# A change to a kernel

A Trainium2 kernel in raw Bass. Each change is traced through the code before it is run; then its result is given, and at the end why.

## The inputs

From the reference program:

~~~python
kernel_name = 'mk_flamingo_gated_d1_seqx_r4_1cbab5'
~~~

The reference program's inputs, by name, type and shape:

~~~text
x: float32 [2, 1024, 256]
ctx_1024: float32 [2, 64, 256]
g_xattn: float32 [1]
g_ffn: float32 [1]
L0_xattn_Wq: float32 [256, 1024]
L0_xattn_Wk: float32 [256, 1024]
L0_xattn_Wv: float32 [256, 1024]
L0_xattn_Wo: float32 [1024, 256]
L0_xattn_bo: float32 [256]
L0_ffn_gate_w: float32 [256, 8]
L0_ffn_w1: float32 [8, 256, 1024]
L0_ffn_b1: float32 [8, 1024]
L0_ffn_w2: float32 [8, 1024, 256]
L0_ffn_b2: float32 [8, 256]
~~~

## The kernel

This version passes the check below. Parts that the changes do not touch are left out, as marked.

~~~python
import concourse.bass as bass
from concourse import mybir
from contextlib import ExitStack
def gated_cross_attention_moe_kernel(nc, x, xT, ctx_tokens, g_xattn, g_ffn, Wq, Wk, Wv, Wo, bo,
                                     gate_w, w1, b1, w2, b2, out):
    f32 = mybir.dt.float32
    f32r = mybir.dt.float32r
    u32 = mybir.dt.uint32
    i32 = mybir.dt.int32
    ALU = mybir.AluOpType
    ACT = mybir.ActivationFunctionType
    AX = mybir.AxisListType.X
    ds = bass.ds
    P = 128
    B, M, D = ctx_tokens.shape
    S = out.shape[0] // B
# ... lines 17 to 19 left out
    E, _, F = w1.shape
    TOP = 2
    NT = B * S // P
    TB = S // P
    KD = D // P
    NP = HD // P
    NF = F // P
    HM = H * M
    CH = 512
    NCH = S // CH
    BANK = 512
    NQ = B * TOP
    SCALE = DH ** -0.5
    EPS = 1e-5
    LEAD, LAG = 2, 3
    assert 2 * DH == P and 2 * M == P and B * M == P and TOP == 2 and NCH == 2 and KD == 2
    def x_block(b, t0, t1):
        first = next(n for n, (part, u0, u1) in enumerate(_X_BLOCKS) if part == b and u0 <= t0 and t1 <= u1)
# ... lines 38 to 40 left out
    out_rows = out.rearrange("(b p t) d -> p b t d", b=B, t=TB)
# ... lines 42 to 48 left out
        (cursor if at is None else at)[0] = offset + (size + 31) // 32 * 32
# ... lines 50 to 77 left out
    idx = place("idx", [P, B, E], u32)
    idxf = place("idxf", [P, TOP])
    hot = place("hot", [P, TOP, E])
    share = place("share", [P, TOP])
    mix = place("mix", [P, TOP + 1, E])
    b1T = place("b1T", [P, E, NF])
    b2T = place("b2T", [P, E, KD])
    b1m = place("b1m", [P, TOP, NF, E])
# ... lines 86 to 88 left out
    b1sel = place("b1sel", [P, B, TOP, NF])
    b2sel = place("b2sel", [P, B, KD])
    swt = place("swt", [P, NQ])
# ... lines 92 to 102 left out
    kT_sb = place("kT_sb", [P, NP, B, M], at=first)
    vT_sb = place("vT_sb", [P, NP, B, M], at=first)
# ... lines 105 to 116 left out
    stage_w2 = [place("stage_w2_0", [P, NF, D], at=first2)]
    w1_hi = place("w1_hi", [P, KD, F], f32r, at=first2)
    w1_lo = place("w1_lo", [P, KD, F], f32r, at=first2)
    w2_hi = [place("w2_hi_0", [P, NF, D], f32r, at=first2)]
    w2_lo = [place("w2_lo_0", [P, NF, D], f32r, at=first2)]
# ... lines 122 to 136 left out
    a_hi = place("a_hi", [P, KD, B * HM], f32r, at=second)
    a_lo = place("a_lo", [P, KD, B * HM], f32r, at=second)
    vw = place("vw", [P, B * NP, 2 * D], f32r, at=second)
# ... lines 140 to 154 left out
    stage_w2.append(place("stage_w2_1", [P, NF, D], at=second2))
# ... lines 156 to 160 left out
    w2_hi.append(place("w2_hi_1", [P, NF, D], f32r, at=second2))
    w2_lo.append(place("w2_lo_1", [P, NF, D], f32r, at=second2))
# ... lines 163 to 174 left out
    with stack:
        ps = stack.enter_context(nc.psum_tensor("ps", [P, 8, BANK], f32))
        def sem(name):
            return stack.enter_context(nc.semaphore(name))
        ld_ctx, ld_wo = (sem("ld_" + n) for n in ("ctx", "wo"))
        ld_wv = [sem(f"ld_wv_{i}") for i in range(2)]
        ld_wq = [sem(f"ld_wq_{i}") for i in range(2)]
        ld_wk = [sem(f"ld_wk_{i}") for i in range(2)]
        ld_x = [sem(f"ld_x_{i}") for i in range(4)]
        ld_g, ld_bo, ld_gate, ld_b12 = sem("ld_g"), sem("ld_bo"), sem("ld_gate"), sem("ld_b12")
        ld_b2 = sem("ld_b2")
        mixT_done, mixT_ready, b2_done, b2_added = (sem(n) for n in ("mixT_done", "mixT_ready", "b2_done", "b2_added"))
        tile_done, tile_ready = sem("tile_done"), sem("tile_ready")
        ident_ready, zeros_ready, rows_ready = sem("ident_ready"), sem("zeros_ready"), sem("rows_ready")
        warm_ready, guess_ready = sem("warm_ready"), sem("guess_ready")
        bias_done = sem("bias_done")
        tanh_done, tg_spread, tg_ready = sem("tanh_done"), sem("tg_spread"), sem("tg_ready")
        grp_done, grp_act, grp_dve = sem("grp_done"), sem("grp_act"), sem("grp_dve")
        grp_hi = sem("grp_hi")
        stats_done, ln_step, pool_step = sem("stats_done"), sem("ln_step"), sem("pool_step")
        ln_ready, xc_ready = sem("ln_ready"), sem("xc_ready")
        xn_ready, xT_done, xhi_ready, xlo_ready = (
            sem(n) for n in ("xn_ready", "xT_done", "xhi_ready", "xlo_ready"))
        scores_done, head_done, max_done, sub_done, exp_done, sum_done, recip_done, mul_done = (
            sem(n) for n in ("scores_done", "head_done", "max_done", "sub_done", "exp_done", "sum_done",
                             "recip_done", "mul_done"))
        pT_done, phi_ready, plo_ready, out_done, x1_done = (
            sem(n) for n in ("pT_done", "phi_ready", "plo_ready", "out_done", "x1_done"))
        y_ready, yT_done, yhi_ready, ylo_ready = (
            sem(n) for n in ("y_ready", "yT_done", "yhi_ready", "ylo_ready"))
        rep_ready, logits_done, idx_ready, gap_ready, gap_done, sel_ready = (
            sem(n) for n in ("rep_ready", "logits_done", "idx_ready", "gap_ready", "gap_done", "sel_ready"))
        stat_out, stat_in, xT_raw, xT_ready = (sem(n) for n in ("stat_out", "stat_in", "xT_raw", "xT_ready"))
        y_rstd, x_rstd, xn_by_dve, w1_first = sem("y_rstd"), sem("x_rstd"), sem("xn_by_dve"), sem("w1_first")
        staged_w1 = [sem("staged_w1_0"), sem("staged_w1_1")]
        staged_half = [sem("staged_half_0"), sem("staged_half_1")]
        staged_w2 = [sem("staged_w2_0"), sem("staged_w2_1")]
        w_hi_done, w_lo_done = sem("w_hi_done"), sem("w_lo_done")
        h_done, gelu_done, hhi_ready, hlo_ready, w2_done = (
            sem(n) for n in ("h_done", "gelu_done", "hhi_ready", "hlo_ready", "w2_done"))
        prod_done, snap_done, csum_done = (sem(n) for n in ("prod_done", "snap_done", "csum_done"))
        sum_ready, wx_hi_done, wx_lo_done = (sem(n) for n in ("sum_ready", "wx_hi_done", "wx_lo_done"))
        w2x_hi_done, w2x_lo_done, hhi_by_act = (sem(n) for n in ("w2x_hi_done", "w2x_lo_done", "hhi_by_act"))
        t_raw, t_hi_done, t_lo_done = (sem(n) for n in ("t_raw", "t_hi_done", "t_lo_done"))
        FREE_BANKS, FREE_GELS, FREE_SPLITS = 2, 4, 4
        PIECES0 = 4
        Y_AT = {5: 8, 6: 9, 7: 10, 8: 15}
        Y_BETWEEN = {4: 11, 5: 12, 6: 13, 7: 14}
        MEANS_AT, PICK_AT, SHARES_AT = 8, 10, 11
        LOGITS = [2, 7]
# ... lines 225 to 232 stand in the diff
        N0 = NCH * NF
        TURN, FINAL = UNITS, 2 * UNITS
        ALPHA, BETA, DELTA, SPARE = 4, 5, 6, 7
        A11, A12, A22, S1, S2, S3, S4 = range(NB)
        T1, T3, T2, T4 = range(4)
        C11, C22, C12, C21 = range(4)
        WX_ORDER = [A22, A11, A12, S1, S3, S2, S4]
# ... lines 240 to 244 left out
        def batch_of(g):
            return expert_of(g) // TOP
        def chunk_of(b, col):
            return col if b == 0 else NCH - 1 - col
        def columns(b, col):
            return ds((b * NCH + chunk_of(b, col)) * CH, CH)
# ... lines 251 to 273 left out
        def sum_is_through(eng, b, c):
            if b == 0:
                eng.wait_ge(w2_done, FREE_SPLITS + h_of(TURN - 1, (C21, C12)[c]) + 1)
            else:
                eng.wait_ge(w2_done, FREE_SPLITS + h_of(LAST, 0) + 2)
                eng.wait_ge(oTT_done, TB // 2)
        oT0_ready, oT1_ready, oTT_done, x2_done, stored = (
            sem(n) for n in ("oT0_ready", "oT1_ready", "oTT_done", "x2_done", "stored"))
# ... lines 282 to 299 left out
        def a_part(w, i):
            half, ct, odd = i // 4, i // 2 % 2, i % 2
            return w[:, ct, :].rearrange("p (b u m x) -> p u m b x", b=B, u=4, x=M)[:, 2 * half + odd, :, :, :]
# ... lines 303 to 305 left out
        STEPS = list(range(-LEAD, NT + LAG))
# ... lines 307 to 320 left out
        def active(t):
            return 0 <= t < NT
# ... lines 323 to 327 left out
        def _(sp):
# ... lines 329 to 360 left out
            for q in range(NQ):
                b, slot, stage = q // TOP, q % TOP, stage_of(q)
                if q < TOP:
                    sp.wait_ge(*((x1_done, 1) if slot == 0 else (scores_done, NT)))
                elif q == TOP:
# ... lines 366 to 368 left out
                sp.wait_ge(idx_ready, b + 1)
# ... lines 370 to 388 left out
            sp.dma_start(out_rows[:, B - 1, T_END - TB:T_END - TB + 2, :], xt[:, T_END:T_END + 2, :]).then_inc(stored, 16)
            for t in range(T_END + 2, NT):
                sp.wait_ge(tile_ready, t - T_END)
                sp.dma_start(out_rows[:, B - 1, t - TB:t - TB + 1, :], xt[:, t:t + 1, :]).then_inc(stored, 16)
            sp.wait_ge(stored, 16 * (NT // 2 + 1))
        @block.gpsimd
        def _(pool):
# ... lines 396 to 404 left out
            def link(ins):
                pn[0] += 1
                ins.then_inc(pool_step, 1)
                pool.wait_ge(pool_step, pn[0])
            def newton(t0, t1, rstd, var, guess):
# ... lines 410 to 413 left out
                link(ts(v, var[:, t0:t1], -0.5, None, ALU.mult))
                for _ in range(3):
                    link(tt(u, v, r, ALU.mult))
                    link(tt(u, u, r, ALU.mult))
                    link(ts(u, u, 1.5, None, ALU.add))
                    link(tt(r, u, r, ALU.mult))
            def y_rstds(i):
                newton(*Y_PARTS[i], rstd2, ve_y, len(X_PARTS) + i + 1)
                pool.sem_inc(y_rstd, 1)
            def step(s, par):
# ... lines 424 to 426 left out
                if active(t) and t < XT0 and t != X_BY_DVE:
# ... lines 428 to 435 left out
                if active(t):
# ... lines 437 to 443 left out
                if active(s + LEAD) and s + LEAD >= XT0:
                    x_scaled(s + LEAD)
                if s == 1:
                    newton(*X_PARTS[1], rstd1, ve_x, 2)
                    pool.sem_inc(x_rstd, 1)
                if s == 4:
                    newton(*X_PARTS[2], rstd1, ve_x, 3)
                    pool.sem_inc(x_rstd, 1)
# ... lines 452 to 462 left out
            pool.wait_ge(sel_ready, 1)
# ... lines 464 to 473 left out
        def _(act):
# ... lines 475 to 484 left out
            def route(b):
                act.wait_ge(gap_ready, b + 1)
                nc.scalar.activation(gap[:, 1:2], gap[:, 0:1], ACT.Tanh, scale=0.5 / S).then_inc(gap_done, 1)
# ... lines 488 to 491 left out
            def w2_high(half):
                rows = slice(half * NF // 2, (half + 1) * NF // 2)
                act.wait_ge(staged_w2[0], 16)
                act.wait_ge(sel_ready, 1)
                nc.scalar.activation(w2_hi[0][:, rows, :], stage_w2[0][:, rows, :], ACT.Copy,
                                     scale=swt[:, 0:1]).then_inc(w_hi_done, 1)
# ... lines 498 to 501 left out
            def group(kind, i):
# ... lines 503 to 509 left out
                if kind == "A":
                    act.wait_ge(grp_done, n + 1)
                    nc.scalar.activation(a_part(a_hi, i), bank.rearrange("p (m b x) -> p m b x", m=4, b=B),
# ... lines 513 to 552 left out
            def step(s, par):
                t = s - 2
                if active(t):
# ... lines 556 to 565 left out
                if active(t) and t >= 2:
# ... lines 567 to 571 left out
                if active(t) and t >= 2:
# ... lines 573 to 583 left out
                if s == NT + 1:
                    w2_high(0)
# ... lines 586 to 588 left out
                if active(s) and s != 1:
# ... lines 590 to 593 left out
            def finish(b, c):
                sum_is_through(act, b, c)
                if b == 0 and c == NCH - 1:
                    act.wait_ge(t_lo_done, 4 * B)
                nc.scalar.activation(oT[:, 0, c * CH:(c + 1) * CH], ps[:, 2 * c, :], ACT.Identity,
                                     bias=b2sel[:, b, 0:1]).then_inc(oT0_ready, 1)
            act.sem_inc(gelu_done, FREE_BANKS)
# ... lines 601 to 606 left out
            def block_high(q, i):
                blk, slot, stage = WX_ORDER[i], q % TOP, stage_of(q)
# ... lines 609 to 611 left out
                if q == NQ - 1:
                    act.wait_ge(prod_done, products(TURN, 0))
                nc.scalar.activation(wx_hi[slot][:, blk, :], raw_block(stage_w1[stage], blk),
                                     ACT.Copy).then_inc(wx_hi_done, 1)
            def rows_high(q, part):
                slot, stage, rows = q % TOP, stage_of(q), slice((1 - part) * UNITS, (2 - part) * UNITS)
                act.wait_ge(staged_w2[stage], 16 if q == 1 else 16 * q)
                act.wait_ge(w2_done, FREE_SPLITS + NCH * NF * (q - 1))
                nc.scalar.activation(w2_hi[slot][:, rows, :], stage_w2[stage][:, rows, :], ACT.Copy,
                                     scale=swt[:, q:q + 1]).then_inc(w2x_hi_done, 1)
            def differences_high(b, i):
                n = T_ORDER[i]
                act.wait_ge(t_raw, 8 * b + T_STEP[n])
                if b > 0:
# ... lines 626 to 633 stand in the diff
                    route(1)
                if n == 8:
                    rows_high(1, 0)
                if n == 9:
                    block_high(1, RAW)
                if n == 10:
                    block_high(1, RAW + 1)
# ... lines 641 to 645 left out
                    differences_high(0, 2 * (n - 12) + 1)
                if n == 14:
                    rows_high(1, 1)
            for n in range(N0):
                act.wait_ge(h_done, n + 1)
                act.wait_ge(hlo_ready, n + 1)
                h_bank = EARLY_BANK[n] if n < 3 else 4 + n % 2
# ... lines 653 to 658 stand in the diff
                if n == NF - 1:
                    for f in BETWEEN:
                        if f in Y_BETWEEN:
                            y_high_1(Y_BETWEEN[f])
                        if f - BETWEEN[0] < RAW:
                            block_high(1, f - BETWEEN[0])
            act.wait_ge(sel_ready, B)
            def snapshot(g, k, bank):
                act.wait_ge(prod_done, products(g, (1, 3, 4)[k]))
                nc.scalar.activation(snap[k][:, :], ps[:, bank, :], ACT.Copy).then_inc(snap_done, 1)
            def gelu(g, i):
                n, f = h_of(g, i), piece_of(g, i)[0]
                if i == C21:
                    act.wait_ge(prod_done, products(g, NB))
                    src = ps[:, ALPHA, :]
                else:
                    act.wait_ge(csum_done, 3 * g + (C11, C22, C12).index(i) + 1)
                    src = snap[{C11: 0, C22: 2, C12: 1}[i]][:, :]
                act.wait_ge(hlo_ready, n + 1)
                nc.scalar.activation(gel[:, n % 4, :], src, ACT.Gelu,
                                     bias=b1sel[:, batch_of(g), expert_of(g) % TOP, f:f + 1],
                                     scale=1.0 if i in (C11, C12) else -1.0).then_inc(gelu_done, 1)
            def unit(g):
# ... lines 682 to 691 left out
                if g == TURN + 1:
                    block_high(q + 1, 0)
                    block_high(q + 1, 1)
                if g == TURN + 2:
                    rows_high(q + 1, 0)
                if g == TURN + 3:
# ... lines 698 to 711 left out
                if g == TURN - 1:
                    differences_high(1, 0)
                    differences_high(1, 1)
                if g == TURN:
                    finish(0, 1)
                if g == TURN + 1:
                    block_high(q + 1, 2)
                if g == TURN + 2:
                    block_high(q + 1, RAW)
                    block_high(q + 1, RAW + 1)
                if g == TURN + 3:
# ... lines 723 to 728 left out
                if g == TURN:
                    finish(0, 0)
                if g == TURN - 1:
# ... lines 732 to 735 left out
                if g == TURN - 1:
                    differences_high(1, 3)
            for g in range(LAST + 1):
                unit(g)
            finish(B - 1, 0)
        @block.vector
        def _(dve):
            ln = [0]
            def link(ins):
                ln[0] += 1
                ins.then_inc(ln_step, 1)
                dve.wait_ge(ln_step, ln[0])
            def norm(t0, t1, mean, rstd, var, parts=range(4)):
# ... lines 749 to 753 left out
                if 0 in parts:
                    tt(d, me, mo, ALU.subtract)
                    tt(m, me, mo, ALU.add)
                    link(tt(v, ce, co, ALU.add))
                    ts(m, m, 0.5, None, ALU.mult)
                    tt(d, d, d, ALU.mult)
                    link(ts(v, v, 1.0 / D, EPS, ALU.mult, ALU.add))
                    link(stt(v, d, 0.25, v, ALU.mult, ALU.add))
                    link(ts(r.bitcast(i32), v.bitcast(i32), -0.5, float(0x5F3759DF), ALU.mult, ALU.add))
                for part in (1, 2, 3):
                    if part in parts:
                        link(stt(u, v, -0.5, r, ALU.mult, ALU.mult))
                        link(tt(u, u, r, ALU.mult))
                        link(stt(r, u, 1.5, r, ALU.add, ALU.mult))
# ... lines 768 to 775 left out
            def x_norm(i):
# ... lines 777 to 779 left out
                dve.sem_inc(guess_ready, 1)
            def group(kind, i):
# ... lines 782 to 790 left out
                if kind == "A":
                    dve.wait_ge(grp_hi, HI_AT[(kind, i)])
                    nc.vector.tensor_tensor(a_part(a_lo, i), bank.rearrange("p (m b x) -> p m b x", m=4, b=B),
# ... lines 794 to 801 left out
            def out_bias(b):
# ... lines 803 to 805 left out
                nc.vector.tensor_tensor(head0, head0, bo_rows[:, :], ALU.add).then_inc(bias_done, 1)
# ... lines 807 to 813 left out
            dve.sem_inc(hlo_ready, FREE_GELS)
# ... lines 815 to 819 left out
            dve.wait_ge(tg_spread, 1)
            nc.vector.tensor_copy(tg[:, :], ps[:, 7, 0:2]).then_inc(tg_ready, 1)
            for g in A0[1:6]:
                group(*g)
            x_low(0)
            for g in A0[6:]:
                group(*g)
# ... lines 827 to 836 stand in the diff
                    route_pick(0)
                t = s - 2
                if active(t):
                    for half in range(2):
                        dve.wait_ge(phi_ready, 2 * t + half + 1)
                        nc.vector.tensor_tensor(pT_lo[:, par, 4 * half:4 * half + 4, :],
                                                ps[:, 4 + half, :].rearrange("p (m i) -> p m i", m=4),
# ... lines 844 to 849 stand in the diff
                    q = (par - 1) % 2
                    dve.wait_ge(exp_done, t + 1)
                    nc.vector.tensor_reduce(sm[:, q, 0:H // 2], sx[:, q, 0:BANK].rearrange("p (h m) -> p h m", m=M),
                                            AX, ALU.add).then_inc(sum_done, 1)
                    dve.wait_ge(sum_done, t + 1)
                    dve.wait_ge(head_done, t + 1)
                    wait_pos(dve, mul_done, 2 * (t - 1))
# ... lines 857 to 867 left out
                if active(t) and t >= 2:
# ... lines 869 to 876 left out
                if active(t):
                    dve.wait_ge(scores_done, t + 1)
                    sc = ps[:, 2 * par:2 * par + 2, :].rearrange("p a (h m) -> p (a h) m", m=M)
                    nc.vector.tensor_reduce(mx[:, par, :], sc, AX, ALU.max, negate=True).then_inc(max_done, 1)
# ... lines 881 to 883 left out
                if active(t):
                    dve.wait_ge(max_done, t + 1)
                    wait_pos(dve, pT_done, 2 * (t - 1))
                    nc.vector.tensor_tensor(sx[:, par, 0:BANK].rearrange("p (h m) -> p h m", m=M),
                                            sc[:, 0:H // 2, :],
                                            mx[:, par, 0:H // 2].unsqueeze(2).broadcast_to([P, H // 2, M]),
                                            ALU.add).then_inc(sub_done, 1)
# ... lines 891 to 909 left out
                        y_tile(y)
                if s == ROUTE0 - 1:
                    route_means(0)
                if s == NT - 1:
                    w1_low_first()
                if s == NT:
                    w1_low(0)
                    route_shares(0)
                if s == NT + 1:
                    w1_low(1)
                    w2_low(0)
            def residual(t):
                tile = xt[:, ds(t, 1), :].rearrange("p o d -> p (o d)")
                q = t % 2
                dve.wait_ge(out_done, t + 1)
                nc.vector.tensor_tensor(tile, ps[:, 6, q * D:(q + 1) * D], tile, ALU.add).then_inc(x1_done, 1)
            def residual_stats(t):
                dve.wait_ge(x1_done, t + 1)
                nc.vector.bn_stats(stats2[:, t, :], xt[:, t, :]).then_inc(stats_done, 1)
                stats_at[0] += 1
                stats_of[("x1", t)] = stats_at[0]
            def y_guess(i):
# ... lines 932 to 934 left out
                dve.sem_inc(guess_ready, 1)
# ... lines 936 to 945 left out
            def route_means(b):
                link(nc.vector.tensor_reduce(rep[:, :], ysum[:, :, b * TB:(b + 1) * TB], AX, ALU.add))
                nc.vector.tensor_copy(repb[:, :, :], rep[:, :].unsqueeze(2).broadcast_to([P, KD, P])).then_inc(rep_ready, 1)
            def route_pick(b):
                dve.wait_ge(logits_done, b + 1)
                link(nc.vector.tensor_copy(lg[:, :], ps[:, LOGITS[b], D:D + E]))
                link(nc.vector.max(top[:, :], lg[:, :]))
                nc.vector.max_index(idx[:, b, :], top[:, :], lg[:, :]).then_inc(idx_ready, 1)
                nc.vector.tensor_tensor(gap[:, 0:1], top[:, 0:1], top[:, 1:2], ALU.subtract).then_inc(gap_ready, 1)
                dve.wait_ge(idx_ready, b + 1)
                link(nc.vector.tensor_copy(idxf[:, :], idx[:, b, 0:TOP]))
                nc.vector.tensor_tensor(hot[:, :, :], iota[:, :].unsqueeze(1).broadcast_to([P, TOP, E]),
                                        idxf[:, :].unsqueeze(2).broadcast_to([P, TOP, E]), ALU.is_equal)
            def route_shares(b):
                sw = swt[:, b * TOP:(b + 1) * TOP]
                dve.wait_ge(gap_done, b + 1)
                if b == 0:
                    dve.wait_ge(ld_b12, 32)
                nc.vector.tensor_scalar(share[:, 0:1], gap[:, 1:2], 0.5, 0.5, ALU.mult, ALU.add)
                link(nc.vector.tensor_scalar(share[:, 1:2], gap[:, 1:2], -0.5, 0.5, ALU.mult, ALU.add))
                nc.vector.tensor_tensor(b1m[:, :, :, :], b1T[:, :, :].rearrange("p e f -> p f e").unsqueeze(1).broadcast_to([P, TOP, NF, E]),
                                        hot[:, :, :].unsqueeze(2).broadcast_to([P, TOP, NF, E]), ALU.mult)
                link(nc.vector.tensor_scalar(sw, share[:, :], tg[:, 1:2], None, ALU.mult))
                nc.vector.tensor_reduce(b1sel[:, b, :, :], b1m[:, :, :, :], AX, ALU.add)
                nc.vector.tensor_scalar(mix[:, 0, :], hot[:, 0, :], sw[:, 0:1], None, ALU.mult)
                link(nc.vector.tensor_scalar(mix[:, 1, :], hot[:, 1, :], sw[:, 1:2], None, ALU.mult))
                link(nc.vector.tensor_tensor(mix[:, 2, :], mix[:, 0, :], mix[:, 1, :], ALU.add))
                link(nc.vector.tensor_tensor(b2m[:, :, :], b2T[:, :, :].rearrange("p e k -> p k e"),
                                             mix[:, 2, :].unsqueeze(1).broadcast_to([P, KD, E]), ALU.mult))
                link(nc.vector.tensor_reduce(b2sel[:, b, :], b2m[:, :, :], AX, ALU.add))
                dve.sem_inc(sel_ready, 1)
            def w1_low_first():
                cols = slice(0, F // 4)
                dve.wait_ge(w_hi_done, 1)
                nc.vector.tensor_tensor(w1_lo[:, :, cols], stage_w1[0][:, :, cols],
                                        as_f32(w1_hi[:, :, cols]), ALU.subtract).then_inc(w1_first, 1)
            def w1_low(half):
                cols = slice(F // 2 if half else F // 4, (half + 1) * F // 2)
                dve.wait_ge(w_hi_done, half + 1)
                nc.vector.tensor_tensor(w1_lo[:, :, cols], stage_w1[0][:, :, cols],
                                        as_f32(w1_hi[:, :, cols]), ALU.subtract).then_inc(w_lo_done, 1)
            def w2_low(half):
                rows = slice(half * NF // 2, (half + 1) * NF // 2)
                dve.wait_ge(w_hi_done, 2 + half + 1)
                nc.vector.scalar_tensor_tensor(w2_lo[0][:, rows, :], stage_w2[0][:, rows, :], swt[:, 0:1],
# ... lines 991 to 995 left out
            def block_sum(q, i):
# ... lines 997 to 1003 left out
                nc.vector.tensor_tensor(raw_block(nxt, blk), raw_block(nxt, blk), raw_block(nxt, other),
                                        ALU.add).then_inc(sum_ready, 1)
            def block_low(q, i):
                blk, slot = WX_ORDER[i], q % TOP
                dve.wait_ge(wx_hi_done, counted(q, i + 1, NB))
                if q == TOP and i == 0:
# ... lines 1010 to 1013 left out
            def rows_low(q, part):
                slot, rows = q % TOP, slice((1 - part) * UNITS, (2 - part) * UNITS)
                dve.wait_ge(w2x_hi_done, counted(q, part + 1, 2))
                nc.vector.scalar_tensor_tensor(w2_lo[slot][:, rows, :], stage_w2[stage_of(q)][:, rows, :],
                                               swt[:, q:q + 1], as_f32(w2_hi[slot][:, rows, :]), ALU.mult,
                                               ALU.subtract).then_inc(w2x_lo_done, 1)
            tt, stt = nc.vector.tensor_tensor, nc.vector.scalar_tensor_tensor
            def whole(b, n, k, col):
                cols = columns(b, col)
                tt(traw[b][:, n, :], as_f32(yT_hi[:, k, cols]), as_f32(yT_lo[:, k, cols]), ALU.add).then_inc(t_raw, 1)
            def differences(b, i):
                t1, t2, t3, t4 = (traw[b][:, n, :] for n in (T1, T2, T3, T4))
                if i == 0:
                    dve.wait_ge(ylo_ready, (b + 1) * TB)
                    whole(b, T3, 0, 1)
                if i == 1:
                    whole(b, T1, 0, 0)
                if i == 2:
                    dve.wait_ge(t_raw, 8 * b + 2)
                    tt(t1, t1, t3, ALU.subtract).then_inc(t_raw, 1)
                if i == 3:
                    whole(b, T2, 1, 1)
                if i == 4:
                    dve.wait_ge(t_raw, 8 * b + 4)
                    tt(t3, t2, t3, ALU.subtract).then_inc(t_raw, 1)
                if i == 5:
                    dve.wait_ge(t_raw, 8 * b + 5)
                    stt(t2, t1, -1.0, t2, ALU.mult, ALU.subtract).then_inc(t_raw, 1)
                if i == 6:
                    whole(b, T4, 1, 0)
                if i == 7:
                    dve.wait_ge(t_raw, 8 * b + 7)
                    stt(t4, t2, -1.0, t4, ALU.mult, ALU.subtract).then_inc(t_raw, 1)
# ... lines 1047 to 1066 left out
            def along_expert_0(n):
                if n == 1:
                    y_guess(3)
                if n == 2:
                    differences(0, 0)
                    differences(0, 1)
# ... lines 1073 to 1075 left out
                if n == 4:
                    differences(0, 2)
                if n == 5:
                    y_low_1(Y_AT[6])
                    differences(0, 3)
# ... lines 1081 to 1084 left out
                    block_sum(1, 1)
                if n == MEANS_AT:
                    route_means(1)
                if n == 9:
                    block_sum(1, 2)
                    block_sum(1, 3)
                if n == PICK_AT:
                    route_pick(1)
                    differences(0, 6)
                if n == SHARES_AT:
                    route_shares(1)
                    differences(0, 7)
                if n == 12:
                    block_low(1, RAW)
                    block_low(1, RAW + 1)
                if n == 13:
                    block_low(1, RAW + 2)
                    differences_low(0, 0)
                if n == 14:
                    block_low(1, RAW + 3)
                    differences_low(0, 1)
# ... lines 1106 to 1113 stand in the diff
                nc.vector.tensor_tensor(tiles, ps[:, back_bank(pair), :].rearrange("p (t d) -> p t d", t=2), tiles,
                                        ALU.add).then_inc(x2_done, 1)
            def b2_mix():
                dve.wait_ge(mixT_done, 1)
                nc.vector.tensor_copy(mixT[:, :], ps[0:E, DELTA, 0:P]).then_inc(mixT_ready, 1)
            def b2_row():
                dve.wait_ge(b2_done, 1)
                tiles = xt[:, T_END:NT, :]
                row = ps[:, BETA, 0:D].unsqueeze(1).broadcast_to([P, NT - T_END, D])
                nc.vector.tensor_tensor(tiles, row, tiles, ALU.add).then_inc(b2_added, 1)
            def finish(b, c):
                sum_is_through(dve, b, c)
                if b == 0 and c == NCH - 1:
                    dve.wait_ge(t_lo_done, 4 * B)
                nc.vector.tensor_scalar(oT[:, 1, c * CH:(c + 1) * CH], ps[:, 2 * c + 1, :], b2sel[:, b, 1:2],
                                        None, ALU.add).then_inc(oT1_ready, 1)
            for n in range(N0):
                low(n)
                along_expert_0(n)
                if n == NF - 1:
                    for f in BETWEEN:
# ... lines 1135 to 1138 left out
                        if f == BETWEEN[1]:
                            differences(0, 4)
                        if f == BETWEEN[3]:
                            differences(0, 5)
                            block_sum(1, 0)
            def block_total(g, k):
                bank, part, product = ((BETA, 0, 2), (ALPHA, 2, 5), (DELTA, 1, 6))[k]
                dve.wait_ge(prod_done, products(g, product))
                dve.wait_ge(snap_done, 3 * g + part + 1)
                nc.vector.tensor_tensor(snap[part][:, :], ps[:, bank, :], snap[part][:, :],
                                        ALU.add).then_inc(csum_done, 1)
            def unit(g):
                q = expert_of(g)
                if g > 0:
                    remainder(g - 1, C21)
                if g == TURN:
                    differences_low(1, 2)
                if g == FINAL:
                    block_low(q, RAW + 3)
# ... lines 1158 to 1165 stand in the diff
                    block_low(q + 1, 2)
                if g == 2:
                    block_low(q + 1, RAW)
                    block_low(q + 1, RAW + 1)
                    differences(1, 5)
                if g == TURN - 1:
                    block_low(q + 1, RAW + 3)
                    rows_low(q + 1, 0)
                if g == TURN:
                    differences_low(1, 3)
                    rows_low(q, 1)
                if g == TURN + 1:
                    block_low(q + 1, 0)
                    block_low(q + 1, 1)
                if g == TURN + 2:
                    block_sum(q + 1, 1)
                    block_sum(q + 1, 2)
                if g == TURN + 3:
                    block_low(q + 1, RAW)
                    block_low(q + 1, RAW + 1)
                    rows_low(q + 1, 0)
                if g == FINAL:
                    b2_mix()
                    rows_low(q, 1)
# ... lines 1190 to 1192 left out
                if g == 1:
                    differences(1, 3)
                if g == TURN - 1:
                    differences_low(1, 0)
                if g == TURN:
                    finish(0, 1)
                block_total(g, 1)
                if g in (FINAL + 1, FINAL + 2):
                    second_residual(2 * (g - FINAL - 1) + 1)
                if g == FINAL:
                    b2_row()
                block_total(g, 2)
# ... lines 1205 to 1210 stand in the diff
                    block_sum(q + 1, 3)
                    differences(1, 4)
                if g == 2:
                    block_low(q + 1, RAW + 2)
                    differences(1, 6)
                    differences(1, 7)
                if g == TURN - 1:
                    differences_low(1, 1)
                if g == TURN:
                    finish(0, 0)
                if g == TURN + 1:
                    block_low(q + 1, 2)
                    block_sum(q + 1, 0)
                if g == TURN + 2:
                    block_sum(q + 1, 3)
                if g == TURN + 3:
                    block_low(q + 1, RAW + 2)
                remainder(g, C12)
            for g in range(LAST + 1):
                unit(g)
            remainder(LAST, C21)
            finish(B - 1, 0)
# ... lines 1233 to 1237 left out
            nc.vector.tensor_tensor(pair, ps[:, TILE_HOME[0][0], :].rearrange("p (t d) -> p t d", t=2), pair,
                                    ALU.add).then_inc(tile_ready, 1)
            for t in range(T_END + 2, NT):
                dve.wait_ge(tile_done, t - T_END)
                nc.vector.tensor_tensor(xt[:, t, :], tile_acc(t - T_END), xt[:, t, :], ALU.add).then_inc(tile_ready, 1)
        @block.tensor
        def _(pe):
# ... lines 1245 to 1315 left out
            def step(s, par):
                t = s - 2
                if active(t):
# ... lines 1319 to 1345 left out
                if active(t) and t < XT0:
# ... lines 1347 to 1360 left out
                if active(t):
# ... lines 1362 to 1371 left out
                    if t == ROUTE0 + 1:
                        pe.wait_ge(idx_ready, 1)
# ... lines 1374 to 1392 left out
                if active(t):
# ... lines 1394 to 1413 left out
            def route(b):
                pe.wait_ge(rep_ready, b + 1)
# ... lines 1416 to 1419 left out
                last.then_inc(logits_done, 1)
            def first_layer(c, f):
                n, tok = c * NF + f, c * CH
# ... lines 1423 to 1432 left out
            pe.sem_inc(w2_done, FREE_SPLITS)
            def token_tile(g, i, j):
                q, f, n = expert_of(g), piece_of(g, i)[0], h_of(g, i)
                first, last = q == TOP and f == 0, (g, i) == (LAST, C21)
                slot, toks, acc = q % TOP, slice(j * P, (j + 1) * P), tile_acc(j)
# ... lines 1438 to 1441 left out
            def b2_mix():
                pe.wait_ge(csum_done, 3 * FINAL)
                nc.tensor.transpose(ps[0:E, DELTA, 0:P], mix[:, TOP, :], ident[:, :]).then_inc(mixT_done, 1)
# ... lines 1445 to 1451 left out
                    pe.wait_ge(hlo_ready, n + 1 + FREE_GELS)
                hi, lo = (w[:, f, d * P:(d + 1) * P] for w in (w_hi, w_lo))
                last = three(ps[:, c * KD + d, :], hi, lo, h_hi[:, n % 4, :], h_lo[:, n % 4, :], start, stop)
                if d == KD - 1:
                    last.then_inc(w2_done, 1)
            def second_layer(c, f):
                for d in range(KD):
# ... lines 1459 to 1465 stand in the diff
            def half_of(g, i, d):
                (f, c), q, n = piece_of(g, i), expert_of(g), h_of(g, i)
                slot = q % TOP
                if g % UNITS == 0 and i == C11 and d == 0:
                    pe.wait_ge(w2x_lo_done, counted(q, 2, 2))
                if g == TURN and i in (C11, C22) and d == 0:
                    pe.wait_ge(oT0_ready, (C11, C22).index(i) + 1)
                    pe.wait_ge(oT1_ready, (C11, C22).index(i) + 1)
                if q < TOP:
                    second_layer_half(c, f, n, d, w2_hi[slot], w2_lo[slot], False, (g, i) == (TURN - 1, (C21, C12)[c]))
                    return
                if c == 0:
                    second_layer_half(c, f, n, d, w2_hi[slot], w2_lo[slot], q == TOP and f == UNITS, (g, i) == (LAST, C12))
# ... lines 1479 to 1485 left out
            def back(pair):
                ready = NCH if pair < TB // 2 else NCH + 1
                pe.wait_ge(oT0_ready, ready)
                pe.wait_ge(oT1_ready, ready)
                pe.wait_ge(csum_done, (3 * (FINAL + 1), 3 * (FINAL + 1) + 1, 3 * (FINAL + 2), 3 * (FINAL + 2) + 1,
                                       3 * LAST + 1, 3 * LAST + 3)[pair])
# ... lines 1492 to 1494 left out
                                               oT[:, j % KD, t0:t0 + P], ident[:, :])
                last.then_inc(oTT_done, 1)
            def y_transpose_1(t):
                if t == TB:
                    pe.wait_ge(x1_done, NT)
                if t == TB + 1:
                    pe.wait_ge(gelu_done, FREE_BANKS + 3)
# ... lines 1502 to 1508 stand in the diff
                            continue
                        if f == NF // 2:
                            pe.wait_ge(w_lo_done, 2)
# ... lines 1512 to 1521 stand in the diff
                    for f in BETWEEN:
                        if f == NF // 2:
                            pe.wait_ge(w_lo_done, PIECES0)
                        second_layer(c, f)
                        y_transpose_1(Y_BETWEEN[f])
            def weights(g, blk):
                if g % UNITS == 0:
                    pe.wait_ge(wx_lo_done, counted(expert_of(g), WX_ORDER.index(blk) + 1, NB))
                slot, cols = expert_of(g) % TOP, slice(g % UNITS * P, (g % UNITS + 1) * P)
# ... lines 1531 to 1534 left out
            def differences(g, n):
                if g in (0, TURN):
                    pe.wait_ge(t_lo_done, 4 * batch_of(g) + T_ORDER.index(n) + 1)
                return t_hi[:, n, :], t_lo[:, n, :]
# ... lines 1539 to 1543 left out
            def product_1(g):
                pe.wait_ge(gelu_done, FREE_BANKS + h_of(g, 0) - (g == 0))
                if g == TURN:
                    pe.wait_ge(ylo_ready, NT)
                product(ALPHA, weights(g, A11), tokens(g, 0, 0), True, False)
            def product_2(g):
                if g == 0:
                    pe.wait_ge(gelu_done, FREE_BANKS + N0)
                else:
                    pe.wait_ge(csum_done, 3 * (g - 1) + 1)
                if g == FINAL + 1:
                    pe.wait_ge(b2_added, 1)
                if g in (FINAL + 2, FINAL + 3):
                    pe.wait_ge(x2_done, 2 * (g - FINAL - 1))
                product(BETA, weights(g, A12), tokens(g, 1, 0), True, True)
            def product_6(g):
                pe.wait_ge(snap_done, 3 * g + 1)
                product(ALPHA, weights(g, S2), differences(g, T2), False, False)
            def product_5(g):
                wait_pos(pe, csum_done, 3 * g)
                if g == FINAL:
                    pe.wait_ge(mixT_ready, 1)
                if g in (FINAL + 1, FINAL + 2):
                    pe.wait_ge(x2_done, 2 * (g - FINAL - 1) + 1)
                product(DELTA, weights(g, S1), differences(g, T1), True, False)
            def product_7(g):
                pe.wait_ge(snap_done, 3 * g + 2)
                product(ALPHA, weights(g, S3), differences(g, T3), False, False)
            def product_3(g):
                pe.wait_ge(snap_done, 3 * g + 3)
                product(DELTA, weights(g, S4), tokens(g, 1, 1), False, True)
# ... lines 1575 to 1592 stand in the diff
                product_1(g)
                behind_unit(g, 2)
                product_2(g)
                behind_unit(g, 3)
                product_6(g)
                behind_unit(g, 4)
                product_5(g)
                behind_unit(g, 5)
                product_7(g)
                behind_unit(g, 6)
                product_3(g)
                behind_unit(g, 7)
                product_4(g)
# ... lines 1606 to 1615 stand in the diff
                if g == FINAL:
                    b2_mix()
                product_2(g)
                behind_unit(g, 2)
                product_6(g)
                behind_unit(g, 3)
                product_5(g)
                behind_unit(g, 4)
# ... lines 1624 to 1627 left out
                product_7(g)
                behind_unit(g, 5)
                product_3(g)
                behind_unit(g, 6)
                product_4(g)
                behind_unit(g, 7)
            def last_tiles(g):
                for i in (C22, C12):
                    for d in range(KD):
                        half_of(g, i, d)
                for d in range(KD):
                    half_of(g, C11, d)
                for pair in (TB // 2, TB // 2 + 1):
                    back(pair)
                pe.wait_ge(hlo_ready, h_of(g, C21) + 1 + FREE_GELS)
                for j in range(CH // P):
# ... lines 1644 to 1651 stand in the diff
                    unit(g)
            last_tiles(LAST)
_INS = ["x", "ctx_1024", "g_xattn", "g_ffn", "L0_xattn_Wq", "L0_xattn_Wk", "L0_xattn_Wv", "L0_xattn_Wo",
        "L0_xattn_bo", "L0_ffn_gate_w", "L0_ffn_w1", "L0_ffn_b1", "L0_ffn_w2", "L0_ffn_b2"]
_X_BLOCKS = [(0, 0, 2), (0, 2, 4), (0, 4, 8), (1, 0, 8)]
def _laid_out(a, name):
    import numpy as _np
# ... lines 1659 to 1692 left out
~~~

## The check

Each version is built for the chip and then run in the instruction-level simulator with its race detector on. The run must end, and the outputs must be finite and agree with the reference within bounds. A version can fail by a data race, a semaphore race, a deadlock, NaN or inf, wrong values, a read of memory that it has not written, or a refusal by the build. The simulator fills memory that was never written with NaN and refuses most reads of bytes that still belong to an earlier tile. The race detector takes semaphore waits and drains, with what follows from them, as order. Queue order serves between TensorE's matmuls and transposes, except in the row-tile case below; on another engine it does not order a compute instruction's write after an earlier compute instruction's read, whatever the distance. It also counts as data races, when nothing orders them, two engines on one PSUM bank and 32-partition quadrant, reads included; two matmuls from different row tiles of one tiling mode into one bank and quadrant; and two Pool instructions in which different Q7 cores both read or both write the same 16 partitions, the cores being counted from each operand's start partition. A wait on an engine's compute instruction covers its earlier compute instructions. Most reads of SBUF or PSUM bytes last written under another tensor's name are refused, padding included.

## Change 1, to the kernel above

~~~diff
--- before.py
+++ after.py
@@ -225,8 +225,7 @@
         EARLY = {NT: (0, 1), NT + 1: (2,)}
         EARLY_BANK = [2, 3, 7]
         OWN_BANK = 5
-        def behind(c):
-            return 4 if c == 0 else 2
+        BEHIND = 4
         BETWEEN = range(4, NF)
         UNITS = NF // 2
         LAST = (NQ - 1) * UNITS - 1
@@ -626,8 +625,6 @@
                     act.wait_ge(prod_done, products(TURN - 1, {T2: 3, T1: 4, T3: 5, T4: 7}[n]))
                 nc.scalar.activation(t_hi[:, n, :], traw[b][:, n, :], ACT.Copy).then_inc(t_hi_done, 1)
             def along_expert_0(n):
-                if n == 2:
-                    w2_high(1)
                 if n in Y_AT:
                     y_high_1(Y_AT[n])
                 if n == SHARES_AT:
@@ -653,6 +650,7 @@
                 nc.scalar.activation(gel[:, n % 4, :], ps[:, h_bank, :], ACT.Gelu,
                                      bias=b1sel[:, 0, 0, n % NF:n % NF + 1]).then_inc(gelu_done, 1)
                 if n == 0:
+                    w2_high(1)
                     act.wait_ge(out_done, NT)
                 high(n)
                 along_expert_0(n)
@@ -827,10 +825,9 @@
             x_low(1)
             x_stats(2, range(TB // 2, TB))
             def step(s, par):
-                if active(s - LAG):
+                if active(s - LAG) and s != NT + 1:
                     residual(s - LAG)
-                    if s != NT + 1:
-                        residual_stats(s - LAG)
+                    residual_stats(s - LAG)
                 if s in (6, 10):
                     y_guess((s - 6) // 4)
                 if s == ROUTE0:
@@ -844,6 +841,7 @@
                                                 as_f32(pT_hi[:, par, 4 * half:4 * half + 4, :]),
                                                 ALU.subtract).then_inc(plo_ready, 1)
                 if s == NT + 1:
+                    residual(s - LAG)
                     residual_stats(s - LAG)
                 t = s - 1
                 if active(t):
@@ -1106,8 +1104,7 @@
                     differences_low(0, 2)
                 if n == 15:
                     rows_low(1, 0)
-                    differences(1, 0)
-                    differences(1, 1)
+                    rows_low(1, 1)
             def second_residual(pair):
                 tiles = xt[:, 2 * pair:2 * pair + 2, :]
                 dve.wait_ge(oTT_done, pair + 1)
@@ -1158,8 +1155,8 @@
                 block_total(g, 0)
                 if g == 0:
                     differences_low(0, 3)
-                    rows_low(1, 1)
                     block_low(q + 1, 0)
+                    differences(1, 0)
                 if g == 1:
                     block_sum(q + 1, 0)
                     block_sum(q + 1, 1)
@@ -1205,6 +1202,7 @@
                 remainder(g, C22)
                 if g == 0:
                     block_low(q + 1, 1)
+                    differences(1, 1)
                     differences(1, 2)
                 if g == 1:
                     block_sum(q + 1, 2)
@@ -1459,7 +1457,7 @@
                     second_layer_half(c, f, c * NF + f, d, w2_hi[0], w2_lo[0], f == 0, False)
             def behind_unit(g, part):
                 if g == 0:
-                    f, c = NF - 2 + part // KD, NCH - 1
+                    f, c = NF - BEHIND + part // KD, NCH - 1
                     second_layer_half(c, f, c * NF + f, part % KD, w2_hi[0], w2_lo[0], False, False)
                     return
                 half_of(g - 1, part // KD, part % KD)
@@ -1502,7 +1500,6 @@
                 pe.wait_ge(ylo_ready, max(TB, t - 1))
                 y_transpose(t, 6 + t % 2, 0)
             for c in range(NCH):
-                lag = behind(c)
                 for f in range(NF):
                     if c == 0:
                         if f < 3:
@@ -1512,10 +1509,10 @@
                     first_layer(c, f)
                     if c * NF + f in Y_AT:
                         y_transpose_1(Y_AT[c * NF + f])
-                    if c == 0 and f == lag:
+                    if c == 0 and f == BEHIND:
                         pe.wait_ge(w_lo_done, 3)
-                    if f >= lag:
-                        second_layer(c, f - lag)
+                    if f >= BEHIND:
+                        second_layer(c, f - BEHIND)
                     if c * NF + f == PICK_AT:
                         route(1)
                 if c == 0:
@@ -1575,18 +1572,6 @@
             def product_4(g):
                 pe.wait_ge(csum_done, 3 * g + 2)
                 product(ALPHA, weights(g, A22), differences(g, T4), False, True)
-            def first_unit(g):
-                product_1(g)
-                behind_unit(g, 0)
-                product_2(g)
-                behind_unit(g, 1)
-                product_6(g)
-                behind_unit(g, 2)
-                product_5(g)
-                product_7(g)
-                behind_unit(g, 3)
-                product_3(g)
-                product_4(g)
             def unit_at_turn(g):
                 behind_unit(g, 0)
                 behind_unit(g, 1)
@@ -1606,10 +1591,10 @@
             def unit(g):
                 backs = g - FINAL - 1 if g in (FINAL + 1, FINAL + 2) else None
                 behind_unit(g, 0)
-                if g in (1, TURN + 1):
+                if g in (0, 1, TURN + 1):
                     behind_unit(g, 1)
                 product_1(g)
-                if g not in (1, TURN + 1):
+                if g not in (0, 1, TURN + 1):
                     behind_unit(g, 1)
                 if backs is not None:
                     back(2 * backs)
@@ -1644,8 +1629,7 @@
                     last = token_tile(g, C21, j)
                     if j > 0:
                         last.then_inc(tile_done, 1)
-            first_unit(0)
-            for g in range(1, LAST + 1):
+            for g in range(LAST + 1):
                 if g == TURN:
                     unit_at_turn(g)
                 else:
~~~

### Trace

1. The hunks, in order.
- `behind(c)` (4 for c = 0, 2 for c = 1) becomes `BEHIND = 4`.
- ACT: `w2_high(1)` moves from `along_expert_0(2)` to just after gelu n = 0 (`w_hi_done`, `w2_hi[0]`).
- DVE `step`: at s = NT+1, `residual(s - LAG)` moves after the `pT_lo` subtracts (bank 6, banks 4 and 5, `x1_done`).
- DVE n = 15: `rows_low(1, 1)` moves in from `unit(0)`. `differences(1, 0)` and `differences(1, 1)` move out to `unit(0)` (`w2x_lo_done`, `t_raw`, `traw[1]`).
- PE `behind_unit(0, part)`: f starts at NF − 4, not NF − 2.
- PE loop: lag 4 on both chunks. `first_unit` is removed, and `unit(0)` runs eight parts (`w2_done`, banks 2 and 3, h slots).

2. Numbers. `along_expert_0` runs to n = 15, so N0 = 16, NF = 8, UNITS = 4, TURN = 4, FINAL = 8, NQ = 4, LAST = 11. From 2M = P and BM = P, B = 2. `Y_AT` reaches tile 15, so NT = 16 and TB = 8.

3. Coverage of the second layer. Chunk 0 is unchanged: f = 4..7 gives f = 0..3, and BETWEEN gives f = 4..7. For chunk 1, the loop at f = 4..7 (n = 12..15) now issues `second_layer(1, 0..3)`, which is h indices 8..11. `unit(0)` calls parts 0..7, so f = 4 + part // 2 = 4..7 with d = 0, 1, which is h 12..15. Each (f, d) appears once. `start` is still `f == 0` only, into `ps[:, c * KD + d, :]`, banks 2 and 3. `w2_done` still gains 16 increments in h order before unit 1.

4. The h slots, `h_hi[:, n % 4]`. Can ACT write slot n % 4 before the PE has read h n−4? The wait inside `high(n)` and `low(n)` is left out. The pre-increment `pe.sem_inc(w2_done, FREE_SPLITS)` of 4 matches four slots, so writing h n needs second layer n−4. In PE order, `first_layer(1, 4)` (n = 12) is followed at once by `second_layer(1, 0)` (h 8). That needs `hlo_ready` ≥ 8 + 1 + 4, meaning low(8), which is long done. high(12) then gets h 8, and high(15) gets h 11, issued in the loop. Chunk 0 runs this lag-4 pattern with the same indices shifted by 8. No cycle arises.

5. `rows_low(1, 1)` at DVE n = 15 waits for `w2x_hi_done` ≥ counted(1, 2, 2), which is `rows_high(1, 1)` on ACT at n = 14. That waits for `staged_w2` ≥ 16 and `w2_done` ≥ 4 + 16·0 = 4. ACT reaches that point after gelu 14 and high(14), which need second layer h 10. h 10 needs low(10), and the DVE passed that earlier. The wait is met. Its increments of `w2x_lo_done` stay in the order part 0, part 1. The consumer `pe.wait_ge(w2x_lo_done, counted(q, 2, 2))` counts the same two.

6. `w2_high(1)` at ACT n = 0 waits for `staged_w2[0]` ≥ 16 and `sel_ready` ≥ 1, both already required by `w2_high(0)` at s = NT+1. The order of `w_hi_done` increments is w1, w1, w2 half 0, w2 half 1. No other increment of it is printed between n = 0 and n = 2. It writes rows 4..7 of `w2_hi[0]`, placed `at=first2`. Could earlier tenants of those bytes still be in use? Rows 0..3 of the same tensor were written earlier still. The write now comes before `act.wait_ge(out_done, NT)`, and the placement lines that show which tensor shared those bytes are left out. The DVE reader `w2_low(1)` waits for `w_hi_done` ≥ 4, so that read is ordered.

7. `residual(14)` at s = 17 now follows the `pT_lo` subtracts for t = 15. Those wait for `phi_ready` 31 and 32, which depend on the PE transposes of tile 15. Does the PE need `x1_done` from tile 14 before those transposes? The PE step lines are left out. The out matmul for tile 15 needs `plo_ready` and shares bank 6 with tile 14's read. Both `plo` and `residual(14)` still run within DVE step 17, and neither needs out 15. `residual_stats(14)` keeps its `dve.wait_ge(x1_done, t + 1)`. The `x1_done` order is unchanged.

8. `differences(1, 0)` and `differences(1, 1)` move later. Step 0 keeps `dve.wait_ge(ylo_ready, 16)`. The new order is step 0, then step 1 directly before step 2. Step 2 reads t1 and t3 after `dve.wait_ge(t_raw, 8 * b + 2)` = 10, which covers both writes. Batch 0's last step ran at n = 11, so batch 1's increments remain 9, 10, 11. Writing `traw[1]` later only adds order behind earlier tenants, and ACT's readers wait on `t_raw`.

9. PE `unit(0)` against ACT and DVE. Part 0 and part 1 (h 12) need low(12). Then `product_1(0)` writes ALPHA = 4 after `gelu_done` ≥ 2 + 16 − 1 = 17, taking h_of(0, 0) = N0. That is gelu 14, the last reader of bank 4. `product_2(0)` writes BETA = 5 after `gelu_done` ≥ 18, gelu 15. Parts 2 and 3 (h 13), 4 and 5 (h 14), and 6 and 7 (h 15) need low(15) at the latest. low(15) needs high(15), which needs h 11, already issued. `snapshot` waits for `prod_done` counts 1, 3 and 4. Gelu C11 (n = 16) waits for `csum_done` ≥ 1 and `hlo_ready` ≥ 17, low(12). Its split needs h 12, done at the top of `unit(0)`.

10. The tail of `unit(0)`. `product_4(0)` waits for `csum_done` ≥ 2, from `block_total(0, 1)`. The printed DVE order puts `block_total(g, 1)` and `block_total(g, 2)` before `remainder(g, C22)`. At most the C11 remainder (h 16, needing h 12) comes before them. C22 (h 17) needs h 13, parts 2 and 3, issued before `product_5`. C12 (h 18) needs h 14, part 5, before `product_3`. C21 (h 19) needs h 15, part 7, which now follows `product_4(0)`. Part 7 needs only low(15). DVE's `remainder(0, C21)` opens `unit(1)` and waits behind it. This is the same shape as every g ≥ 1 but g = TURN, with h index n+4 following h n by one unit. The `weights` and `differences` waits for g = 0 are tied to the products, whose order 1, 2, 6, 5, 7, 3, 4 is unchanged. `differences_low(0, 3)` still follows `block_total(0, 0)`, ahead of `product_4`. Removing `first_unit` drops no wait, because it held only calls.

11. `w2` buffers read later. `w2_hi[0]` is now read through `unit(0)`. `rows_high(2, ·)` overwrites slot 0 after `w2_done` ≥ 4 + 16 = 20, all of expert 0. That is reached at part 7. Banks 2 and 3 continue with `half_of` in TensorE order, and the Trainium skill page "PSUM — Partial Sum Buffer" states that matmuls start and complete in program order.

12. Weighing. The printed counts and orders close in steps 3 to 5 and 8 to 11, with no cycle and no unordered access. Points that rest on omitted lines include earlier tenants under the early `w2_high(1)` write, and the PE waits around bank 6 at s = 17. The riskiest new access is that early write. Its printed closers are `act.wait_ge(sel_ready, 1)` and gelu 0's `act.wait_ge(h_done, n + 1)`, which orders it after the PE's attention work issued before `first_layer(0, 0)`. A data race there is possible but not shown. The forecast is a pass.

Verdict before the run: it passes the check (chance of passing: 77 in 100).

### Result

The version failed with a data race.

~~~text
PsumBankConflict: PSUM bank conflict (core 0): PE WRITE(ps) and the earlier DVE READ(ps) both use PSUM bank 6, partitions 0-31, and nothing orders them: the earlier instruction is DVE instruction #273 and engine PE is only synchronized with DVE instructions through #271.
Prior Instruction I-2110 : DVE TensorTensor wait:S[out_done]>=15 out=[dt.float32@xt_49_set+3584:[[4096, 128], [1, 256]]] in=[dt.float32@ps_set+3072:[[4096, 128], [1, 256]], dt.float32@xt_49_set+3584:[[4096, 128], [1, 256]]] op=AluOpType.add  update:S[x1_done]++1
Current Instruction I-3732 :  PE Matmult wait:S[plo_ready]>=31 out=[dt.float32@ps_set+3328:[[4096, 128], [1, 256]]] in=[dt.float32r@vw_118_set+4096:[[8192, 128], [1, 256]], dt.float32r@pT_hi_120_set+1024:[[2048, 128], [1, 128]]] start_tensor_calc=True stop_tensor_calc=False tile_size=(128, 128) tile_position=(0, 0) 
~~~

## Trying a fix

The current instruction is PE's first out matmul of tile 15. It waits for `plo_ready` >= 31 and writes ps from column 3328 = 6·512 + 256, bank 6. The prior one is DVE #273, `residual(14)`: `out_done` >= 15 and a read from column 3072 of the same bank. In DVE step s = NT + 1 = 17 the change puts this read behind both `pT_lo` subtracts of t = 15, which raise `plo_ready` to 31 and 32. Count 31 therefore covers only #271, the first subtract. Before the change the read preceded it and was covered. Step 7 of the trace missed that link. A repair must put the read before count 31. A PE wait on `x1_done` at the printed top of its step would likely deadlock, since the subtracts need tile 15's transposes. So only that DVE move is reversed; `residual_stats(14)` stays behind.

~~~diff
--- before.py
+++ after.py
@@ -826,7 +826,8 @@
             x_stats(2, range(TB // 2, TB))
             def step(s, par):
-                if active(s - LAG) and s != NT + 1:
+                if active(s - LAG):
                     residual(s - LAG)
-                    residual_stats(s - LAG)
+                    if s != NT + 1:
+                        residual_stats(s - LAG)
                 if s in (6, 10):
                     y_guess((s - 6) // 4)
@@ -842,5 +843,4 @@
                                                 ALU.subtract).then_inc(plo_ready, 1)
                 if s == NT + 1:
-                    residual(s - LAG)
                     residual_stats(s - LAG)
                 t = s - 1
~~~

`residual(14)` again precedes the subtract that raises `plo_ready` to 31, so PE's wait covers its read of bank 6. The `x1_done` order and count stay the same, and the DVE step matches the passing kernel. No new wait arises. What may still hide is the early `w2_high(1)` write, whose placement lines are left out, or a left-out wait around `unit(0)`. The printed counts for both close, so a pass is likelier. Chance of passing: 77 in 100.

The patched version passed the check.

The pass confirms that restoring `residual(14)` ahead of the subtracts removes the conflict: a cure by real order, checked in the simulator and not run on a chip. It gives up one part of the change, that DVE move; the early `w2_high(1)` and the lag of 4 stay, though no hunk was tested alone. The deadlock of a PE wait is a guess at left-out lines. "A repair must put the read before count 31" is too strict: a PE wait for `x1_done` >= 15 placed directly before that out matmul would also order the read, and it would not deadlock if both halves of tile 15's transposes are issued before it, which the left-out PE lines do not show. "The printed counts for both close" claims too much, because the bytes under `w2_high(1)` rest on left-out placement.

## Why change 1 failed

Before the change, queue position protected the read: by the check's rule, a wait on an engine's compute instruction covers its earlier compute instructions. The deciding rule is in the check and in the Trainium skill page "PSUM — Partial Sum Buffer": two engines on one bank and quadrant must be kept apart by order, because they collide if they access it at the same time, even at different columns. That page reports `PSUM_COLLISION` and wrong data for colliding readers, so on a chip an overlap could raise that error and give the residual read wrong values.

The trace in hindsight. Step 7 stood on the fault and tested the wrong property. It said that the out matmul for tile 15 "needs `plo_ready` and shares bank 6 with tile 14's read", then closed with "Both `plo` and `residual(14)` still run within DVE step 17, and neither needs out 15." That speaks to a deadlock, not to a bank conflict.

The printed code pointed to it. `residual` reads `ps[:, 6, q * D:(q + 1) * D]`, and the change moves that read across `.then_inc(plo_ready, 1)`, the increment that step 7 said the out matmul needs.

Step 12 ranked the early `w2_high(1)` write as riskier. The patched version keeps that write where the change put it, and passes. Step 12 also listed the PE waits around bank 6 at s = 17 as resting on omitted lines and still forecast a pass; that open point was the fault.

To carry over. When a change moves a PSUM access later in its engine's queue, list the semaphore increments it crosses and check whether a later access by another engine to the same bank and quadrant, at any columns, was ordered only by waits on those increments.
